# A change to a kernel

A Trainium2 kernel in raw Bass. Each change is traced through the code before it is run; then its result is given, and at the end why.

## The inputs

From the reference program:

~~~python
kernel_name = 'mk_conv_preact_d2_conv_nchw32_r4_a6f6dc'
_drawn_inputs = setup_inputs
def setup_inputs(seed: int=0):
    np.random.seed(seed)
    _w = jnp.asarray
    def _rec_inputs():
        import jax
        import jax.numpy as jnp
        _gk = jax.random.key(seed)
        x = -0.0003482 + 1 * jax.random.normal(jax.random.fold_in(_gk, 1), (16, 32, 48, 48), jnp.float32)
        return x
    x = _rec_inputs()
    def _L0_conv_setup():
        import jax, jax.numpy as jnp
        import numpy as np
        K = 9
        PAD = 4
        N_OUT, C_IN = (32, 32)
        def _gaussian_kernels(weight, k):
            sx, sy = (weight[..., 0], weight[..., 1])
            rad = weight[..., 2] / 180.0 * jnp.pi
            c, s = (jnp.cos(rad), jnp.sin(rad))
            sx2, sy2 = (sx * sx, sy * sy)
            a = c * c * sx2 + s * s * sy2
            b = c * s * (sx2 - sy2)
            d = s * s * sx2 + c * c * sy2
            det = a * d - b * b
            ia, ib, id_ = (d / det, -b / det, a / det)
            ax = jnp.arange(k, dtype=jnp.float32) - k // 2
            xx = ax[None, :]
            yy = ax[:, None]
            q = ia[..., None, None] * (xx * xx) + 2.0 * ib[..., None, None] * (xx * yy) + id_[..., None, None] * (yy * yy)
            ker = jnp.exp(-0.5 * q)
            return ker / jnp.sum(ker, axis=(-2, -1), keepdims=True)
        key = jax.random.key(seed)
        k1, k2, k3, k4, k5 = jax.random.split(key, 5)
        x = jax.random.normal(k1, (16, C_IN, 48, 48), jnp.float32)
        sx = jax.random.uniform(k2, (N_OUT, C_IN), jnp.float32, 0.2, 4.0)
        sy = jax.random.uniform(k3, (N_OUT, C_IN), jnp.float32, 0.2, 4.0)
        th = jax.random.uniform(k4, (N_OUT, C_IN), jnp.float32, 0.0, 2.0 * np.pi)
        weight = jnp.stack([sx, sy, th], axis=-1)
        bias = jax.random.normal(k5, (N_OUT,), jnp.float32) * 0.01
        return {'x': x, 'weight': weight, 'bias': bias}
    _L0_conv_all = _L0_conv_setup()
    _L0_conv_in = {k: v for k, v in _L0_conv_all.items() if k in ('weight', 'bias')}
    del _L0_conv_all
    def _L1_conv_setup():
        import jax, jax.numpy as jnp
        import numpy as np
        key = jax.random.key(seed)
        k1, k2 = jax.random.split(key)
        x = jax.random.normal(k1, (8, 32, 63, 63), dtype=jnp.float32)
        weight = jax.random.normal(k2, (32, 32, 5, 5), dtype=jnp.float32)
        return {'x': x, 'weight': weight}
    _L1_conv_all = _L1_conv_setup()
    _L1_conv_in = {k: v for k, v in _L1_conv_all.items() if k in ('weight',)}
    del _L1_conv_all
    return {'x': x, 'L0_conv_weight': _L0_conv_in['weight'], 'L0_conv_bias': _L0_conv_in['bias'], 'L1_conv_weight': _L1_conv_in['weight']}
def setup_inputs(seed=0):
    import zlib
    import numpy as np
    out = dict(_drawn_inputs(seed))
    spreads = {}
    factors = {'L0_conv_bias': 8.0}
    for name, (base, spread) in spreads.items():
        noise = np.random.default_rng([zlib.crc32(name.encode()), seed]).standard_normal(out[name].shape)
        drawn = base * np.exp(spread * noise) if base else spread * noise
        out[name] = jnp.asarray(drawn.astype(out[name].dtype))
    for name, factor in factors.items():
        out[name] = (out[name] * factor).astype(out[name].dtype)
    return out
~~~

## The kernel

This version passes the check below.

~~~python
from contextlib import ExitStack
import numpy as np
import concourse.bass as bass
from concourse import mybir
ALU = mybir.AluOpType
ACT = mybir.ActivationFunctionType
AX_X = mybir.AxisListType.X
F32 = mybir.dt.float32
F16 = mybir.dt.float16
BF16 = mybir.dt.bfloat16
I32 = mybir.dt.int32
RMAX = bass.bass_isa.ReduceOp.max
P = 128
B, C, H, W = 16, 32, 48, 48
RB = P // C
T = H // RB
IMG = 2
NP = B // IMG
PAIR = T * IMG * W
GROUPS = 16
N_GROUP = (C // GROUPS) * H * W
U = W // 3
OUTN = T * IMG * U
STREAMS = (1, 2, 0, 3, 4)
K1, K2 = 9, 5
PAD1 = 4
G1, G2 = 3, 2
KB1, KB2 = 3, 2
U1, U2 = U + G1 - 1, U + G2 - 1
W1 = 3 * (U1 - 1) + 5
W2 = W + 4
R1, R2 = T * IMG, (T + 1) * IMG
X_SCALE = 64.0
W1_SCALE = 4096.0
W2_SCALE = 8192.0
G_FACTOR = (0.5, -0.5, 1 / 6, 1 / 6, 1.0)
EPS = 1e-5
ROUND = 12582912.0
TWO_PI = 6.2831850
NE = KB1 * RB
SPOS = {j: i + 1 for i, j in enumerate((3, 1, 2, 0, 4))}
PRESUM = (1, 2, 0, 4)
W2SRC = (5, 6, 0, 11, 0)
W2COUNT = (2, 4, 6, 8, 9)
SMALL = 10
XDMA, ZDMA = RB, 6
def table_constants():
    kr = np.arange(P)[:, None] // C
    e = np.arange(NE)[None, :]
    yy = (RB * (e // RB) - e % RB + kr - PAD1).astype(np.float32)
    mask = np.where(np.abs(yy) <= PAD1, 0.0, -1e30).astype(np.float32)
    grp = (np.arange(P) % C) // (C // GROUPS)
    gm = (grp[:, None] == grp[None, :]).astype(np.float32) / np.float32(N_GROUP)
    return np.concatenate([yy, yy * yy, mask, gm], axis=1).astype(np.float32)
def build(nc, x, w0, bias, w1, tables, out):
    with ExitStack() as ctx:
        def sb(name, shape, dt=F32):
            return ctx.enter_context(nc.sbuf_tensor(name, shape, dt))
        def sem(name):
            return ctx.enter_context(nc.semaphore(name))
        X = sb("X", [P, NP * PAIR])
        P1 = sb("P1", [P, R1, W1])
        Z = sb("Z", [P, R2, W])
        P2 = sb("P2", [P, R2, W2])
        pre = {1: sb("pre1", [P, 4, R1 * U1]), 2: sb("pre2", [P, 4, R2 * U2])}
        s32 = {1: sb("s32_1", [P, 5, R1 * U1]), 2: sb("s32_2", [P, 5, R2 * U2])}
        hi = {1: sb("hi1", [P, 5, R1, U1], F16), 2: sb("hi2", [P, 5, R2, U2], F16)}
        lo = {1: sb("lo1", [P, 5, R1, U1], F16), 2: sb("lo2", [P, 5, R2, U2], F16)}
        wh = {1: sb("wh1", [P, 5, G1 * KB1 * P], F16), 2: sb("wh2", [P, 5, G2 * KB2 * P], F16)}
        wl = {1: sb("wl1", [P, 5, G1 * KB1 * P], F16), 2: sb("wl2", [P, 5, G2 * KB2 * P], F16)}
        m1b = {1: sb("m1b1", [P, OUTN]), 2: sb("m1b2", [P, OUTN])}
        psum_ = {1: sb("ps1", [P, OUTN]), 2: sb("ps2", [P, OUTN])}
        pdif = {1: sb("pd1", [P, OUTN]), 2: sb("pd2", [P, OUTN])}
        osc = {1: sb("osc1", [P, 4]), 2: sb("osc2", [P, 4])}
        bias_c = {1: sb("bias1", [P, 1]), 2: sb("bias2", [P, 1])}
        warm = sb("warm", [P, 1])
        junk = sb("junk", [P, 2, T * W], BF16)
        sums = {1: sb("sums1", [P, 4]), 2: sb("sums2", [P, 4])}
        mom = {1: sb("mom1", [P, 2, IMG]), 2: sb("mom2", [P, 2, IMG])}
        msq = {1: sb("msq1", [P, IMG]), 2: sb("msq2", [P, IMG])}
        var = {1: sb("var1", [P, IMG]), 2: sb("var2", [P, IMG])}
        vare = {1: sb("vare1", [P, IMG]), 2: sb("vare2", [P, IMG])}
        std = {1: sb("std1", [P, IMG]), 2: sb("std2", [P, IMG])}
        rcp = {1: sb("rcp1", [P, IMG]), 2: sb("rcp2", [P, IMG])}
        gsc = {1: sb("gsc1", [P, IMG]), 2: sb("gsc2", [P, IMG])}
        gof = {1: sb("gof1", [P, IMG]), 2: sb("gof2", [P, IMG])}
        tab = sb("tab", [P, 3 * NE + P])
        yy_t, yy2_t, mask_t = (tab[:, i * NE:(i + 1) * NE] for i in range(3))
        group_t = tab[:, 3 * NE:3 * NE + P]
        prm = sb("prm", [P, C, 3])
        turn = sb("turn", [P, 2, C])
        rnd = sb("rnd", [P, 2, C])
        rnd2 = sb("rnd2", [P, 2, C])
        frac = sb("frac", [P, 2, C])
        sc = sb("sc", [P, 2, C])
        scq = sb("scq", [P, 2, C])
        wq = sb("wq", [P, 2, C])
        q = sb("q", [P, 16, C])
        bt = sb("bt", [P, NE, C])
        ca = pre[2][:, :, 0:NE * C]
        ak = sb("ak", [P, 4, C])
        arg = sb("arg", [P, K1, NE * C])
        ker = arg
        gt = sb("gt", [P, 5, G1 * NE * C])
        ksg = sb("ksg", [P, G1, C])
        ksum = sb("ksum", [P, C])
        krec = sb("krec", [P, C])
        rs = sb("rs", [P, 5, C])
        NW2 = KB2 * RB
        stage = sb("stage", [P, C, NW2 * K2])
        g2t = sb("g2t", [P, 8, NW2, C])
        wmax = sb("wmax", [P, 1])
        wall = sb("wall", [P, 1])
        wclamp = sb("wclamp", [P, 1])
        wpow = sb("wpow", [P, 1], I32)
        winv = sb("winv", [P, 1], I32)
        wsj = sb("wsj", [P, 4])
        banks = ctx.enter_context(nc.psum_tensor("banks", [P, 8, 512], F32))
        BANK = {1: (0, 1, 2, 3, 4), 2: (5, 6, 0, 1, 2)}
        STAT = {1: banks[:, 7, 0:4], 2: banks[:, 7, 4:8]}
        x_loaded = sem("x_loaded")
        tab_loaded = sem("tab_loaded")
        prm_loaded = sem("prm_loaded")
        bias_loaded = sem("bias_loaded")
        stage_loaded = sem("stage_loaded")
        z_loaded = sem("z_loaded")
        stored = sem("stored")
        pads_zero = sem("pads_zero")
        stage_zero = sem("stage_zero")
        consts_set = sem("consts_set")
        sums_done = {1: sem("sums1_done"), 2: sem("sums2_done")}
        stat_mm = {1: sem("stat1_mm"), 2: sem("stat2_mm")}
        small = {1: sem("small1"), 2: sem("small2")}
        std_done = {1: sem("std1_done"), 2: sem("std2_done")}
        norm_done = {1: sem("norm1_done"), 2: sem("norm2_done")}
        pre_done = {1: sem("pre1_done"), 2: sem("pre2_done")}
        s_done = {1: sem("s1_done"), 2: sem("s2_done")}
        hi_done = {1: sem("hi1_done"), 2: sem("hi2_done")}
        lo_done = {1: sem("lo1_done"), 2: sem("lo2_done")}
        conv_mm = {1: sem("conv1_mm"), 2: sem("conv2_mm")}
        m1_read = {1: sem("m1_read1"), 2: sem("m1_read2")}
        mid_done = {1: sem("mid1_done"), 2: sem("mid2_done")}
        res_done = {1: sem("res1_done"), 2: sem("res2_done")}
        out_done = {1: sem("out1_done"), 2: sem("out2_done")}
        dve_w = sem("dve_w")
        pool_w = sem("pool_w")
        sin_done = sem("sin_done")
        exp_done = sem("exp_done")
        wh1_done = sem("wh1_done")
        wl1_done = sem("wl1_done")
        wh2_done = sem("wh2_done")
        wl2_done = sem("wl2_done")
        wmax_done = sem("wmax_done")
        def pair(n):
            return X[:, bass.ds(n * PAIR, PAIR)]
        def image(n, i):
            return pair(n).rearrange("p (t m x) -> p t m x", t=T, m=IMG)[:, :, i, :]
        def cols(n, v):
            return pair(n).rearrange("p (r u v) -> p (r u) v", u=U, v=3)[:, :, v]
        USED = {1: {0: (1, U1), 1: (1, U1 - 1), 2: (1, U1 - 1), 3: (0, U1), 4: (0, U1 - 1)},
                2: {0: (0, U2), 1: (0, U2), 2: (0, U2), 3: (0, U2), 4: (0, U2 - 1)}}
        NU = {1: U1, 2: U2}
        def dcol(c, k, j):
            lo_, hi_ = USED[c][j]
            return (P1 if c == 1 else P2)[:, :, 3 * lo_ + k:3 * (hi_ - 1) + k + 1:3]
        def tiles(buf, c, i, j):
            lo_, hi_ = USED[c][j]
            return buf[c][:, i, :].rearrange("p (r u) -> p r u", u=NU[c])[:, :, lo_:hi_]
        def half(buf, c, j):
            lo_, hi_ = USED[c][j]
            if j == 3 and c == 1:
                lo_, hi_ = 1, U1 - 1
            return buf[c][:, j, :, lo_:hi_]
        def full(c, j):
            if j == 3 and c == 1:
                return tiles(s32, 1, 3, 1)
            return tiles(s32, c, j, j)
        def tap2(k):
            return stage[:, :, :].rearrange("p o (e j) -> p e o j", j=K2)[:, :, :, K2 - 1 - k]
        def W2PARTS(j):
            return {0: ((0, tap2(0), 1), (1, tap2(3), 1)),
                    1: ((0, g2t[:, 1, :, :], 2), (1, g2t[:, 2, :, :], 2)),
                    2: ((0, g2t[:, 3, :, :], 3), (1, g2t[:, 4, :, :], 3)),
                    3: ((0, g2t[:, 7, :, :], 3), (1, g2t[:, 6, :, :], 3)),
                    4: ((0, tap2(2), 0),)}[j]
        block = ctx.enter_context(nc.Block())
        def wait(eng, s, v):
            if isinstance(v, int) and v <= 0:
                return
            eng.wait_ge(s, v)
        MARK = {}
        def pre_sum(nce, eng, c, n, i):
            j = PRESUM[i]
            a, b, op = ((1, 2, ALU.add), (1, 2, ALU.subtract), (0, 2, ALU.subtract), (4, 2, ALU.subtract))[i]
            if i == 0:
                eng.wait_ge(norm_done[c], IMG * (n + 1))
                wait(eng, s_done[c], 5 * n)
            nce.tensor_tensor(tiles(pre, c, i, j), dcol(c, a, j), dcol(c, b, j), op).then_inc(pre_done[c], 1)
        def addressed(eng):
            eng.nop(nofuse=True)
            eng.wait_ge(consts_set, 1)
        @block.sync
        def _(sp):
            def rows(dram, n):
                return dram[bass.ds(n * IMG, IMG)].rearrange("m c (t k) x -> k c t m x", k=RB)
            def load(n):
                for k in range(RB):
                    dst = pair(n)[k * C:(k + 1) * C].rearrange("p (t m x) -> p t m x", t=T, m=IMG)
                    sp.dma_start(dst, rows(x, n)[k]).then_inc(x_loaded, 16)
            def store(n):
                sp.wait_ge(out_done[2], 5 * n + 5)
                for k in range(RB):
                    src = pair(n)[k * C:(k + 1) * C].rearrange("p (t m x) -> p t m x", t=T, m=IMG)
                    sp.dma_start(rows(out, n)[k], src).then_inc(stored, 16)
            def shift(n):
                RW = IMG * W
                zf = Z[:, :, :].rearrange("p r x -> p (r x)")
                src = pair(n)
                sp.wait_ge(out_done[1], 5 * n + 5)
                wait(sp, norm_done[2], n)
                sp.dma_start(zf[C:P, 0:PAIR], src[0:P - C, :]).then_inc(z_loaded, 16)
                sp.dma_start(zf[0:C, RW:RW + PAIR], src[P - C:P, :]).then_inc(z_loaded, 16)
                ends = ((0, 0, 1), (1, T, H - 2), (2, T, H - 3), (3, T, 2))
                for k, t, r in ends:
                    kr, tr = r % RB, r // RB
                    sp.dma_start(zf[k * C:(k + 1) * C, t * RW:(t + 1) * RW],
                                 src[kr * C:(kr + 1) * C, tr * RW:(tr + 1) * RW]).then_inc(z_loaded, 16)
            PER = XDMA * 16
            for k in range(2):
                sp.dma_start(prm[k * C:(k + 1) * C], w0.rearrange("o c j -> c o j")).then_inc(prm_loaded, 16)
            load(0)
            sp.wait_ge(stage_zero, 1)
            for k in range(RB):
                sp.dma_start(stage[k * C:(k + 1) * C, :, k * K2:k * K2 + K2 * K2],
                             w1.rearrange("o c i j -> c o (i j)")).then_inc(stage_loaded, 16)
            for k in range(RB):
                sp.dma_start(bias_c[1][k * C:(k + 1) * C, :], bias.rearrange("(o i) -> o i", i=1)).then_inc(bias_loaded, 16)
            sp.wait_ge(x_loaded, PER)
            load(1)
            sp.wait_ge(x_loaded, 2 * PER)
            load(2)
            def step(n, prefetch, last=False):
                if prefetch:
                    sp.wait_ge(x_loaded, PER * (n + 3))
                    load(n + 3)
                if not last:
                    shift(n)
                if not (isinstance(n, int) and n == 0):
                    store(n - 1)
            step(0, True)
            step(1, True)
            with sp.Fori(2, NP - 3) as n:
                step(n, True)
            step(NP - 3, False)
            step(NP - 2, False)
            step(NP - 1, False)
            step(NP, False, last=True)
            sp.wait_ge(stored, 16 * RB * NP)
        @block.vector
        def _(dve):
            count = [0]
            def done(ins):
                count[0] += 1
                ins.then_inc(dve_w, 1)
            def stage_end():
                dve.wait_ge(dve_w, count[0])
            tt, ts, stt = nc.vector.tensor_tensor, nc.vector.tensor_scalar, nc.vector.scalar_tensor_tensor
            def angles():
                dve.wait_ge(prm_loaded, 16 * RB)
                done(ts(turn[:, 0, :], prm[:, :, 2], 1.0 / 360.0, None, ALU.mult))
                done(ts(turn[:, 1, :], prm[:, :, 2], 1.0 / 360.0, 0.25, ALU.mult, ALU.add))
                stage_end()
                done(ts(rnd[:, :, :], turn[:, :, :], ROUND, None, ALU.add))
                stage_end()
                done(ts(rnd2[:, :, :], rnd[:, :, :], -ROUND, None, ALU.add))
                stage_end()
                done(tt(frac[:, :, :], turn[:, :, :], rnd2[:, :, :], ALU.subtract))
                MARK["angle"] = count[0]
            def covariance():
                mul = ALU.mult
                done(tt(wq[:, 0, :], prm[:, :, 0], prm[:, :, 0], mul))
                done(tt(wq[:, 1, :], prm[:, :, 1], prm[:, :, 1], mul))
                dve.wait_ge(sin_done, 1)
                done(tt(scq[:, :, :], sc[:, :, :], sc[:, :, :], mul))
                done(tt(q[:, 0, :], sc[:, 0, :], sc[:, 1, :], mul))
                stage_end()
                done(tt(q[:, 1, :], scq[:, 1, :], wq[:, 0, :], mul))
                done(tt(q[:, 2, :], scq[:, 0, :], wq[:, 1, :], mul))
                done(tt(q[:, 3, :], scq[:, 0, :], wq[:, 0, :], mul))
                done(tt(q[:, 4, :], scq[:, 1, :], wq[:, 1, :], mul))
                done(tt(q[:, 5, :], wq[:, 0, :], wq[:, 1, :], ALU.subtract))
                stage_end()
                done(tt(q[:, 6, :], q[:, 1, :], q[:, 2, :], ALU.add))
                done(tt(q[:, 7, :], q[:, 3, :], q[:, 4, :], ALU.add))
                done(tt(q[:, 8, :], q[:, 0, :], q[:, 5, :], mul))
                stage_end()
                done(tt(q[:, 9, :], q[:, 6, :], q[:, 7, :], mul))
                done(tt(q[:, 10, :], q[:, 8, :], q[:, 8, :], mul))
                stage_end()
                done(tt(q[:, 11, :], q[:, 9, :], q[:, 10, :], ALU.subtract))
                stage_end()
                done(nc.vector.reciprocal(q[:, 12, :], q[:, 11, :]))
                stage_end()
                done(stt(q[:, 13, :], q[:, 7, :], -0.5, q[:, 12, :], mul, mul))
                done(tt(q[:, 14, :], q[:, 8, :], q[:, 12, :], mul))
                done(stt(q[:, 15, :], q[:, 6, :], -0.5, q[:, 12, :], mul, mul))
                stage_end()
            def exponents():
                mul = ALU.mult
                dve.wait_ge(tab_loaded, 16)
                def rows(v):
                    return v.unsqueeze(2).to_broadcast([P, NE, C])
                def chans(v):
                    return v.unsqueeze(1).to_broadcast([P, NE, C])
                cc = arg[:, PAD1, :].rearrange("p (e o) -> p e o", o=C)
                done(tt(cc, rows(yy2_t), chans(q[:, 15, :]), mul))
                done(tt(bt[:, :, :], rows(yy_t), chans(q[:, 14, :]), mul))
                for k in range(1, 5):
                    done(ts(ak[:, k - 1, :], q[:, 13, :], float(k * k), None, mul))
                stage_end()
                done(tt(cc, cc, rows(mask_t), ALU.add))
                stage_end()
                for k in range(1, 5):
                    done(tt(ca[:, k - 1, :].rearrange("p (e o) -> p e o", o=C), cc, chans(ak[:, k - 1, :]), ALU.add))
                stage_end()
                btf = bt[:, :, :].rearrange("p e o -> p (e o)")
                taps = iter(range(K1))
                def next_exponent():
                    t = next(taps, None)
                    if t == PAD1:
                        t = next(taps)
                    if t is not None:
                        k = t - PAD1
                        done(stt(arg[:, t, :], btf, float(k), ca[:, abs(k) - 1, :], mul, ALU.add))
                        if t % 3 == 2:
                            MARK["exponents", t // 3] = count[0]
                small_stats(1, 0, fill=next_exponent)
                for _ in range(K1):
                    next_exponent()
            def tap(k):
                return ker[:, :, :].rearrange("p (g k) e -> p g k e", k=3)[:, :, k, :]
            def gtv(i):
                return gt[:, i, :].rearrange("p (g e) -> p g e", g=G1)
            def kernel_sums():
                for g in range(G1):
                    dve.wait_ge(exp_done, g + 1)
                    done(tt(gtv(0)[:, g], tap(0)[:, g], tap(2)[:, g], ALU.add))
                    stage_end()
                    done(tt(gtv(1)[:, g], gtv(0)[:, g], tap(1)[:, g], ALU.add))
                    stage_end()
                    done(nc.vector.tensor_reduce(ksg[:, g, :], gtv(1)[:, g].rearrange("p (r o) -> p o r", o=C), AX_X, ALU.add))
                stage_end()
                done(tt(ksg[:, 0, :], ksg[:, 0, :], ksg[:, 1, :], ALU.add))
                stage_end()
                done(tt(ksum[:, :], ksg[:, 0, :], ksg[:, 2, :], ALU.add))
                stage_end()
                done(nc.vector.reciprocal(krec[:, :], ksum[:, :]))
                stage_end()
                for j in STREAMS:
                    done(ts(rs[:, j, :], krec[:, :], W1_SCALE * G_FACTOR[j], None, ALU.mult))
                stage_end()
            def kernel_stream(k):
                mul = ALU.mult
                j = STREAMS[k]
                if j == 2:
                    done(tt(gtv(2), tap(1), gtv(0), ALU.subtract))
                    stage_end()
                if j == 3:
                    done(stt(gtv(4), tap(1), 2.0, tap(0), mul, ALU.add))
                    stage_end()
                    done(stt(gtv(3), tap(2), 4.0, gtv(4), mul, ALU.add))
                    stage_end()
                src = {0: tap(0), 4: tap(2)}.get(j)
                if src is None:
                    done(tt(gt[:, j, :].rearrange("p (r o) -> p r o", o=C),
                            gt[:, j, :].rearrange("p (r o) -> p r o", o=C),
                            rs[:, j, :].unsqueeze(1).to_broadcast([P, G1 * NE, C]), mul))
                else:
                    for g in range(G1):
                        done(tt(gt[:, j, g * NE * C:(g + 1) * NE * C].rearrange("p (e o) -> p e o", o=C),
                                src[:, g, :].rearrange("p (e o) -> p e o", o=C),
                                rs[:, j, :].unsqueeze(1).to_broadcast([P, NE, C]), mul))
                MARK["scaled", k] = count[0]
            def layer2_largest():
                dve.wait_ge(stage_loaded, 16 * RB)
                done(nc.vector.tensor_reduce(wmax[:, :], stage[:, :, :].rearrange("p o e -> p (o e)"), AX_X, ALU.max,
                                             apply_absolute_value=True))
                MARK["largest2"] = count[0]
            def layer2_scale():
                dve.wait_ge(wmax_done, 1)
                done(ts(wclamp[:, :], wall[:, :], 1e-30, None, ALU.max))
                stage_end()
                done(ts(wpow[:, :], wclamp[:, :].bitcast(I32), 0x7F800000, None, ALU.bitwise_and))
                stage_end()
                done(ts(winv[:, :], wpow[:, :], -1.0, float(0x7F000000), ALU.mult, ALU.add))
                for f, v in enumerate((1.0, -1.0, 2.0, 4.0)):
                    done(ts(osc[2][:, f:f + 1], wpow[:, :].bitcast(F32), v / (X_SCALE * W2_SCALE), None, ALU.mult))
                stage_end()
                for f, v in enumerate((1.0, 0.5, -0.5, 1 / 6)):
                    done(ts(wsj[:, f:f + 1], winv[:, :].bitcast(F32), v * W2_SCALE, None, ALU.mult))
                stage_end()
                MARK["scale2"] = count[0]
            def low_layer2():
                m = 0
                for k in range(5):
                    j = STREAMS[k]
                    dve.wait_ge(pool_w, W2SRC[k])
                    for g, src, f in W2PARTS(j):
                        m += 1
                        dve.wait_ge(wh2_done, m)
                        sl = slice(g * NW2 * C, (g + 1) * NW2 * C)
                        stt(wl[2][:, j, sl].rearrange("p (e o) -> p e o", o=C), src, wsj[:, f:f + 1],
                            wh[2][:, j, sl].rearrange("p (e o) -> p e o", o=C), ALU.mult, ALU.subtract).then_inc(wl2_done, 1)
            def small_stats(c, n, fill=lambda: None):
                dve.wait_ge(stat_mm[c], n + 1)
                wait(dve, norm_done[c], IMG * n)
                nc.vector.tensor_copy(mom[c][:, :, :].rearrange("p a b -> p (a b)"), STAT[c]).then_inc(small[c], 1)
                mean, ex2 = mom[c][:, 0, :], mom[c][:, 1, :]
                at = SMALL * n
                fill()
                dve.wait_ge(small[c], at + 1)
                stt(msq[c][:, :], mean, -1.0, mean, ALU.mult, ALU.mult).then_inc(small[c], 1)
                fill()
                dve.wait_ge(small[c], at + 2)
                tt(var[c][:, :], ex2, msq[c][:, :], ALU.add).then_inc(small[c], 1)
                fill()
                dve.wait_ge(small[c], at + 3)
                ts(vare[c][:, :], var[c][:, :], 0.0, EPS, ALU.max, ALU.add).then_inc(small[c], 1)
                fill()
                fill()
                dve.wait_ge(std_done[c], n + 1)
                nc.vector.reciprocal(rcp[c][:, :], std[c][:, :]).then_inc(small[c], 1)
                fill()
                dve.wait_ge(small[c], at + 5)
                stt(msq[c][:, :], vare[c][:, :], 1.0 / (X_SCALE * X_SCALE), rcp[c][:, :], ALU.mult, ALU.mult).then_inc(small[c], 1)
                fill()
                dve.wait_ge(small[c], at + 6)
                tt(var[c][:, :], msq[c][:, :], rcp[c][:, :], ALU.mult).then_inc(small[c], 1)
                fill()
                dve.wait_ge(small[c], at + 7)
                ts(msq[c][:, :], var[c][:, :], -0.5, 1.5, ALU.mult, ALU.add).then_inc(small[c], 1)
                fill()
                dve.wait_ge(small[c], at + 8)
                tt(gsc[c][:, :], msq[c][:, :], rcp[c][:, :], ALU.mult).then_inc(small[c], 1)
                fill()
                dve.wait_ge(small[c], at + 9)
                stt(gof[c][:, :], mean, -1.0, gsc[c][:, :], ALU.mult, ALU.mult).then_inc(small[c], 1)
            def stream3(c, n):
                dve.wait_ge(norm_done[c], IMG * (n + 1))
                wait(dve, lo_done[c], 5 * n)
                tt(tiles(s32, c, 3, 3), dcol(c, 3, 3), dcol(c, 1, 3), ALU.subtract).then_inc(s_done[c], 1)
            def make_stream(c, n, i):
                j = PRESUM[i]
                dve.wait_ge(pre_done[c], 4 * n + i + 1)
                if i == 0:
                    dve.wait_ge(s_done[c], 5 * n + 1)
                a, t_, dst = tiles(s32, c, 3, j), tiles(pre, c, i, j), tiles(s32, c, j, j)
                if j == 1:
                    tt(dst, a, t_, ALU.subtract).then_inc(s_done[c], 1)
                elif j == 2:
                    stt(dst, t_, 3.0, a, ALU.mult, ALU.add).then_inc(s_done[c], 1)
                elif j == 0:
                    stt(dst, t_, 2.0, a, ALU.mult, ALU.add).then_inc(s_done[c], 1)
                else:
                    stt(dst, a, -2.0, t_, ALU.mult, ALU.add).then_inc(s_done[c], 1)
            def low_half(c, n, k):
                j = STREAMS[k]
                dve.wait_ge(hi_done[c], 5 * n + k + 1)
                tt(half(lo, c, j), full(c, j), half(hi, c, j), ALU.subtract).then_inc(lo_done[c], 1)
            def own_stream(c, n, i):
                pre_sum(nc.vector, dve, c, n, i)
                make_stream(c, n, i)
            def product(c, k):
                return banks[:, BANK[c][k], 0:OUTN]
            def middle(c, n):
                dve.wait_ge(conv_mm[c], 5 * n + 2)
                dve.wait_ge(m1_read[c], n + 1)
                wait(dve, res_done[c], 3 * n)
                stt(psum_[c][:, :], product(c, 1), osc[c][:, 0:1], m1b[c][:, :], ALU.mult, ALU.add).then_inc(mid_done[c], 1)
                stt(pdif[c][:, :], product(c, 1), osc[c][:, 1:2], m1b[c][:, :], ALU.mult, ALU.add).then_inc(mid_done[c], 1)
            def add_m0(c, n):
                dve.wait_ge(conv_mm[c], 5 * n + 3)
                dve.wait_ge(res_done[c], 3 * n + 1)
                stt(cols(n, 0), product(c, 2), osc[c][:, 0:1], cols(n, 0), ALU.mult, ALU.add).then_inc(out_done[c], 1)
            def add_m3(c, n):
                dve.wait_ge(conv_mm[c], 5 * n + 4)
                dve.wait_ge(res_done[c], 3 * n + 3)
                stt(cols(n, 1), product(c, 3), osc[c][:, 2:3], cols(n, 1), ALU.mult, ALU.add).then_inc(out_done[c], 1)
                stt(cols(n, 2), product(c, 3), osc[c][:, 3:4], cols(n, 2), ALU.mult, ALU.add).then_inc(out_done[c], 1)
                dve.wait_ge(out_done[c], 5 * n + 1)
                stt(cols(n, 0), product(c, 3), osc[c][:, 0:1], cols(n, 0), ALU.mult, ALU.add).then_inc(out_done[c], 1)
            def add_m4(c, n):
                dve.wait_ge(conv_mm[c], 5 * n + 5)
                dve.wait_ge(out_done[c], 5 * n + 3)
                stt(cols(n, 2), product(c, 4), osc[c][:, 0:1], cols(n, 2), ALU.mult, ALU.add).then_inc(out_done[c], 1)
            angles()
            covariance()
            exponents()
            stream3(1, 0)
            own_stream(1, 0, 0)
            kernel_sums()
            kernel_stream(0)
            low_half(1, 0, 0)
            kernel_stream(1)
            own_stream(1, 0, 1)
            own_stream(1, 0, 2)
            low_half(1, 0, 1)
            kernel_stream(2)
            low_half(1, 0, 2)
            kernel_stream(3)
            low_half(1, 0, 3)
            own_stream(1, 0, 3)
            kernel_stream(4)
            low_half(1, 0, 4)
            layer2_largest()
            dve.wait_ge(consts_set, 1)
            def streams_ahead(c, n):
                stream3(c, n)
                make_stream(c, n, 0)
                make_stream(c, n, 1)
                low_half(c, n, 0)
                make_stream(c, n, 2)
                low_half(c, n, 1)
                make_stream(c, n, 3)
            def step(n, prep, ahead, first=False, last=False):
                if first:
                    small_stats(1, 1)
                if last:
                    stream3(2, n - 1)
                    own_stream(2, n - 1, 0)
                    own_stream(2, n - 1, 1)
                    low_half(2, n - 1, 0)
                    own_stream(2, n - 1, 2)
                    low_half(2, n - 1, 1)
                    own_stream(2, n - 1, 3)
                elif not first:
                    streams_ahead(2, n - 1)
                if not first:
                    for k in range(2, 5):
                        low_half(2, n - 1, k)
                if last:
                    add_m3(2, n - 2)
                    add_m4(2, n - 2)
                if not last:
                    middle(1, n)
                if prep:
                    streams_ahead(1, n + 1)
                if not last:
                    add_m0(1, n)
                if prep:
                    low_half(1, n + 1, 2)
                if not last:
                    add_m3(1, n)
                if prep:
                    low_half(1, n + 1, 3)
                if ahead:
                    small_stats(1, n + 2)
                if not last:
                    add_m4(1, n)
                if prep:
                    low_half(1, n + 1, 4)
                if first:
                    layer2_scale()
                    low_layer2()
                if not last and not prep:
                    small_stats(2, n)
                if not first:
                    middle(2, n - 1)
                    add_m0(2, n - 1)
                if prep:
                    small_stats(2, n)
                if not first and (prep or last):
                    add_m3(2, n - 1)
                    add_m4(2, n - 1)
            step(0, True, True, first=True)
            step(1, True, True)
            with dve.Fori(2, NP - 2) as n:
                step(n, True, True)
            step(NP - 2, True, False)
            step(NP - 1, False, False)
            step(NP, False, False, last=True)
        @block.scalar
        def _(act):
            for k in range(2, RB):
                act.dma_start(prm[k * C:(k + 1) * C], w0.rearrange("o c j -> c o j")).then_inc(prm_loaded, 16)
            act.dma_start(tab[:, :], tables).then_inc(tab_loaded, 16)
            def channel_sums(c, n):
                if c == 1:
                    act.wait_ge(x_loaded, 16 * XDMA * (n + 1))
                else:
                    act.wait_ge(out_done[1], 5 * n + 5)
                wait(act, stat_mm[c], n)
                waste = junk[:, c - 1, :].rearrange("p (t x) -> p t x", t=T)
                for i in range(2 * IMG):
                    if i == 0:
                        wait(act, sums_done[c], 2 * IMG * n)
                        addressed(act)
                    else:
                        act.wait_ge(sums_done[c], 2 * IMG * n + i)
                        addressed(act)
                    nc.scalar.activation(waste, image(n, i % IMG), (ACT.Identity, ACT.Square)[i // IMG],
                                         accum_out=sums[c][:, i:i + 1]).then_inc(sums_done[c], 1)
            def standard_deviation(c, n):
                act.wait_ge(small[c], SMALL * n + 4)
                nc.scalar.activation(std[c][:, :], vare[c][:, :], ACT.Sqrt,
                                     scale=1.0 / (X_SCALE * X_SCALE)).then_inc(std_done[c], 1)
            def normalise1(n):
                act.wait_ge(small[1], SMALL * (n + 1))
                wait(act, s_done[1], 5 * n)
                wait(act, pre_done[1], 4 * n)
                act.wait_ge(pads_zero, 1)
                addressed(act)
                for i in range(IMG):
                    dst = P1[:, :, :].rearrange("p (t m) x -> p t m x", m=IMG)[:, :, i, PAD1:PAD1 + W]
                    nc.scalar.activation(dst, image(n, i), ACT.Identity, bias=gof[1][:, i:i + 1],
                                         scale=gsc[1][:, i:i + 1]).then_inc(norm_done[1], 1)
            def normalise2(n):
                act.wait_ge(small[2], SMALL * (n + 1))
                act.wait_ge(z_loaded, ZDMA * 16 * (n + 1))
                wait(act, s_done[2], 5 * n)
                wait(act, pre_done[2], 4 * n)
                for i in range(IMG):
                    src = Z[:, :, :].rearrange("p (t m) x -> p t m x", m=IMG)[:, :, i, :]
                    dst = P2[:, :, :].rearrange("p (t m) x -> p t m x", m=IMG)[:, :, i, :]
                    for d0, d1, ds_, s0, s1, ss in ((1, 1 + W, 1, 0, W, 1), (0, W2, W2 - 1, 1, 3, 1),
                                                    (W + 1, W + 3, 1, W - 2, W - 4, -1)):
                        ins = nc.scalar.activation(dst[:, :, d0:d1:ds_], src[:, :, s0:s1:ss], ACT.Identity,
                                                   bias=gof[2][:, i:i + 1], scale=gsc[2][:, i:i + 1])
                    ins.then_inc(norm_done[2], 1)
            def high_half(c, n, k):
                j = STREAMS[k]
                act.wait_ge(s_done[c], 5 * n + SPOS[j])
                wait(act, conv_mm[c], 5 * n + k + 1 - 5)
                nc.scalar.copy(half(hi, c, j), full(c, j)).then_inc(hi_done[c], 1)
            def read_m1(c, n):
                act.wait_ge(conv_mm[c], 5 * n + 1)
                wait(act, mid_done[c], 2 * n)
                nc.scalar.activation(m1b[c][:, :], banks[:, BANK[c][0], 0:OUTN], ACT.Identity,
                                     bias=bias_c[c][:, 0:1], scale=osc[c][:, 0:1]).then_inc(m1_read[c], 1)
            def high_kernel(k):
                j = STREAMS[k]
                act.wait_ge(dve_w, MARK["scaled", k])
                nc.scalar.copy(wh[1][:, j, :], gt[:, j, :]).then_inc(wh1_done, 1)
            def high_layer2():
                for k in range(5):
                    j = STREAMS[k]
                    act.wait_ge(pool_w, W2SRC[k])
                    act.wait_ge(dve_w, MARK["scale2"])
                    for g, src, f in W2PARTS(j):
                        ins = nc.scalar.mul(wh[2][:, j, g * NW2 * C:(g + 1) * NW2 * C].rearrange("p (e o) -> p e o", o=C),
                                            src, wsj[:, f:f + 1])
                        ins.then_inc(wh2_done, 1)
            act.wait_ge(dve_w, MARK["angle"])
            nc.scalar.activation(sc[:, :, :], frac[:, :, :], ACT.Sin, scale=TWO_PI).then_inc(sin_done, 1)
            channel_sums(1, 0)
            standard_deviation(1, 0)
            act.wait_ge(consts_set, 1)
            nc.scalar.activation(warm[:, :], bias_c[2][:, :], ACT.Exp)
            normalise1(0)
            for g in range(3):
                act.wait_ge(dve_w, MARK["exponents", g])
                nc.scalar.activation(ker[:, 3 * g:3 * g + 3, :], arg[:, 3 * g:3 * g + 3, :], ACT.Exp).then_inc(exp_done, 1)
            high_half(1, 0, 0)
            channel_sums(1, 1)
            high_kernel(0)
            high_kernel(1)
            high_half(1, 0, 1)
            high_half(1, 0, 2)
            high_kernel(2)
            high_half(1, 0, 3)
            high_kernel(3)
            high_half(1, 0, 4)
            high_kernel(4)
            act.wait_ge(bias_loaded, 16 * RB)
            def step(n, prep, ahead, first=False, last=False):
                if first:
                    standard_deviation(1, 1)
                if not first:
                    normalise2(n - 1)
                if prep:
                    normalise1(n + 1)
                if not first:
                    high_half(2, n - 1, 0)
                    high_half(2, n - 1, 1)
                if not last:
                    read_m1(1, n)
                if not first:
                    for k in range(2, 5):
                        high_half(2, n - 1, k)
                if ahead:
                    channel_sums(1, n + 2)
                if prep:
                    for k in range(4):
                        high_half(1, n + 1, k)
                if ahead:
                    standard_deviation(1, n + 2)
                if prep:
                    high_half(1, n + 1, 4)
                if not last:
                    channel_sums(2, n)
                if not last and not prep:
                    standard_deviation(2, n)
                if first:
                    high_layer2()
                if not first:
                    read_m1(2, n - 1)
                if prep:
                    standard_deviation(2, n)
            step(0, True, True, first=True)
            step(1, True, True)
            with act.Fori(2, NP - 2) as n:
                step(n, True, True)
            step(NP - 2, True, False)
            step(NP - 1, False, False)
            step(NP, False, False, last=True)
        @block.gpsimd
        def _(pool):
            nc.gpsimd.memset(stage[:, :, :], 0.0).then_inc(stage_zero, 1)
            nc.gpsimd.memset(P1[:, :, :], 0.0).then_inc(pads_zero, 1)
            for f, v in enumerate((1.0, -1.0, 2.0, 4.0)):
                nc.gpsimd.memset(osc[1][:, f:f + 1], v / (X_SCALE * W1_SCALE))
            nc.gpsimd.memset(bias_c[2][:, :], 0.0).then_inc(consts_set, 1)
            tt, ts = nc.gpsimd.tensor_tensor, nc.gpsimd.tensor_scalar
            count = [0]
            def done(ins):
                count[0] += 1
                ins.then_inc(pool_w, 1)
            def stage_end():
                pool.wait_ge(pool_w, count[0])
            def layer2_taps():
                marks = [0] * 5
                done(tt(g2t[:, 0, :, :], tap2(0), tap2(2), ALU.add))
                done(tt(g2t[:, 2, :, :], tap2(3), tap2(4), ALU.add))
                done(tt(g2t[:, 4, :, :], tap2(4), tap2(3), ALU.subtract))
                done(ts(g2t[:, 7, :, :], tap2(1), 2.0, None, ALU.mult))
                stage_end()
                done(tt(g2t[:, 1, :, :], g2t[:, 0, :, :], tap2(1), ALU.add))
                done(tt(g2t[:, 3, :, :], tap2(1), g2t[:, 0, :, :], ALU.subtract))
                stage_end()
                done(tt(g2t[:, 5, :, :], g2t[:, 7, :, :], tap2(0), ALU.add))
                done(ts(g2t[:, 0, :, :], tap2(2), 4.0, None, ALU.mult))
                stage_end()
                done(tt(g2t[:, 7, :, :], g2t[:, 5, :, :], g2t[:, 0, :, :], ALU.add))
                stage_end()
                done(ts(g2t[:, 5, :, :], tap2(4), 2.0, None, ALU.mult))
                stage_end()
                done(tt(g2t[:, 6, :, :], g2t[:, 5, :, :], tap2(3), ALU.add))
                assert count[0] == W2SRC[3], count[0]
            def pre_sums(c, n):
                for i in range(4):
                    pre_sum(nc.gpsimd, pool, c, n, i)
            def low_kernel(k):
                j = STREAMS[k]
                pool.wait_ge(wh1_done, k + 1)
                tt(wl[1][:, j, :], gt[:, j, :], wh[1][:, j, :], ALU.subtract).then_inc(wl1_done, 1)
            def residual(c, n):
                for i, (v, src) in enumerate(((0, psum_), (1, pdif), (2, psum_))):
                    if i == 0:
                        pool.wait_ge(mid_done[c], 2 * n + 1)
                        if c == 1:
                            pool.wait_ge(norm_done[1], IMG * (n + 1))
                        else:
                            pool.wait_ge(z_loaded, ZDMA * 16 * (n + 1))
                            pool.wait_ge(sums_done[2], 2 * IMG * (n + 1))
                    if i == 1:
                        pool.wait_ge(mid_done[c], 2 * n + 2)
                    addressed(pool)
                    tt(cols(n, v), cols(n, v), src[c][:, :], ALU.add).then_inc(res_done[c], 1)
            pool.wait_ge(pads_zero, 1)
            for k in range(5):
                low_kernel(k)
            def step(n, prep, first=False, last=False):
                if not first and not last:
                    pre_sums(2, n - 1)
                if prep:
                    pre_sums(1, n + 1)
                if not last:
                    residual(1, n)
                if first:
                    pool.wait_ge(dve_w, MARK["largest2"])
                    nc.gpsimd.partition_all_reduce(wall[:, :], wmax[:, :], P, RMAX).then_inc(wmax_done, 1)
                    layer2_taps()
                if not first:
                    residual(2, n - 1)
            step(0, True, first=True)
            step(1, True)
            with pool.Fori(2, NP - 1) as n:
                step(n, True)
            step(NP - 1, False)
            step(NP, False, last=True)
        @block.tensor
        def _(pe):
            KB = {1: KB1, 2: KB2}
            G = {1: G1, 2: G2}
            def stats(c, n):
                pe.wait_ge(sums_done[c], 2 * IMG * (n + 1))
                nc.tensor.matmul(STAT[c], group_t, sums[c][:, :], start=True, stop=True).then_inc(stat_mm[c], 1)
            def spans(c, j, g, b):
                if c == 2:
                    return (0, R1), (IMG * b, IMG * b + R1), (0, U)
                rows_out = ((IMG, R1), (0, R1), (0, R1 - IMG))[b]
                rows_in = ((0, R1 - IMG), (0, R1), (IMG, R1))[b]
                u0 = 1 if g == 0 and j != 4 else 0
                u1 = U - 1 if g == G1 - 1 and j != 0 else U
                return rows_out, rows_in, (u0, u1)
            def conv_stream(c, n, k, first=False):
                j = STREAMS[k]
                groups = 1 if (c == 2 and j == 4) else G[c]
                steps = [(g, b) for g in range(groups) for b in range(KB[c])]
                steps.sort(key=lambda gb: gb != ((1, 1) if c == 1 else (0, 0)))
                dst = banks[:, BANK[c][k], 0:OUTN].rearrange("p (r u) -> p r u", u=U)
                parts = ((wh, hi), (wh, lo), (wl, hi))
                for part, (wbuf, xbuf) in enumerate(parts):
                    if part == 0:
                        pe.wait_ge(hi_done[c], 5 * n + k + 1)
                        if first:
                            pe.wait_ge(wh1_done, k + 1)
                    if part == 1:
                        pe.wait_ge(lo_done[c], 5 * n + k + 1)
                    if part == 2 and first:
                        pe.wait_ge(wl1_done, k + 1)
                    for i, (g, b) in enumerate(steps):
                        block_at = b if c == 1 else KB2 - 1 - b
                        at = (g * KB[c] + block_at) * P
                        (o0, o1), (i0, i1), (u0, u1) = spans(c, j, g, b)
                        ins = nc.tensor.matmul(dst[:, o0:o1, u0:u1], wbuf[c][:, j, at:at + P],
                                               xbuf[c][:, j, i0:i1, g + u0:g + u1],
                                               start=(part == 0 and i == 0),
                                               stop=(part == 2 and i == len(steps) - 1))
                ins.then_inc(conv_mm[c], 1)
            def bank_free(c, n, k, final=False):
                if c == 1:
                    if k < 3:
                        wait(pe, out_done[2], 5 * (n - 2) + (1, 4, 5)[k])
                        if isinstance(n, int) and n == 1:
                            pe.wait_ge(*((m1_read[1], 1), (mid_done[1], 2), (out_done[1], 1))[k])
                    else:
                        wait(pe, out_done[1], 5 * (n - 1) + (4, 5)[k - 3])
                elif k == 0:
                    wait(pe, m1_read[2], n)
                elif k == 1:
                    wait(pe, mid_done[2], 2 * n)
                elif final:
                    pe.wait_ge(out_done[2], 5 * (n - 1) + (1, 4, 5)[k - 2])
                elif k == 2:
                    pe.wait_ge(m1_read[1], n + 2)
                elif k == 3:
                    pe.wait_ge(mid_done[1], 2 * (n + 2))
                else:
                    pe.wait_ge(out_done[1], 5 * (n + 1) + 1)
            def step(n, prep, ahead, first=False, last=False):
                if not last:
                    for k in range(5):
                        bank_free(1, n, k)
                        conv_stream(1, n, k, first)
                        if k == 0 and isinstance(n, int) and n == 1:
                            stats(2, 0)
                        if k == 3 and ahead:
                            stats(1, n + 2)
                if not first:
                    for k in range(5):
                        if isinstance(n, int) and n == 1:
                            parts = W2COUNT[k]
                            pe.wait_ge(wh2_done, parts)
                            pe.wait_ge(wl2_done, parts)
                        bank_free(2, n - 1, k, final=last)
                        conv_stream(2, n - 1, k)
                        if not last and k == (2 if prep else 1):
                            stats(2, n)
            pe.wait_ge(tab_loaded, 16)
            stats(1, 0)
            stats(1, 1)
            step(0, True, True, first=True)
            step(1, True, True)
            with pe.Fori(2, NP - 2) as n:
                step(n, True, True)
            step(NP - 2, True, False)
            step(NP - 1, False, False)
            step(NP, False, False, last=True)
def kernel(x, L0_conv_weight, L0_conv_bias, L1_conv_weight):
    import concourse.bacc as bacc
    from concourse.bass_utils import run_bass_kernel_spmd
    nc = bacc.Bacc("TRN2", target_bir_lowering=False, num_devices=1)
    arrays = {
        "x": np.ascontiguousarray(x),
        "w0": np.ascontiguousarray(L0_conv_weight),
        "bias": np.ascontiguousarray(L0_conv_bias),
        "w1": np.ascontiguousarray(L1_conv_weight),
        "tables": table_constants(),
    }
    args = [nc.dram_tensor(f"in_{k}", a.shape, mybir.dt.from_np(a.dtype), kind="ExternalInput").ap()
            for k, a in arrays.items()]
    out = nc.dram_tensor("out", (B, C, H, W), F32, kind="ExternalOutput").ap()
    build(nc, *args, out)
    r = run_bass_kernel_spmd(nc, [{f"in_{k}": a for k, a in arrays.items()}], core_ids=[0])
    return r.results[0]["out"]
~~~

## The check

Each version is built for the chip and then run in the instruction-level simulator with its race detector on. The run must end, and the outputs must be finite and agree with the reference within bounds. A version can fail by a data race, a semaphore race, a deadlock, NaN or inf, wrong values, a read of memory that it has not written, or a refusal by the build. The simulator fills memory that was never written with NaN and refuses most reads of bytes that still belong to an earlier tile. The race detector takes semaphore waits and drains, with what follows from them, as order. Queue order serves between TensorE's matmuls and transposes, except in the row-tile case below; on another engine it does not order a compute instruction's write after an earlier compute instruction's read, whatever the distance. It also counts as data races, when nothing orders them, two engines on one PSUM bank and 32-partition quadrant, reads included; two matmuls from different row tiles of one tiling mode into one bank and quadrant; and two Pool instructions in which different Q7 cores both read or both write the same 16 partitions, the cores being counted from each operand's start partition. A wait on an engine's compute instruction covers its earlier compute instructions. Most reads of SBUF or PSUM bytes last written under another tensor's name are refused, padding included.

## Change 1, to the kernel above

~~~diff
--- before.py
+++ after.py
@@ -511,8 +511,8 @@
             low_half(1, 0, 3)
             own_stream(1, 0, 3)
             kernel_stream(4)
+            small_stats(1, 1)
             low_half(1, 0, 4)
-            layer2_largest()
             dve.wait_ge(consts_set, 1)
             def streams_ahead(c, n):
                 stream3(c, n)
@@ -522,17 +522,17 @@
                 make_stream(c, n, 2)
                 low_half(c, n, 1)
                 make_stream(c, n, 3)
+            def streams_alone(c, n):
+                stream3(c, n)
+                own_stream(c, n, 0)
+                own_stream(c, n, 1)
+                low_half(c, n, 0)
+                own_stream(c, n, 2)
+                low_half(c, n, 1)
+                own_stream(c, n, 3)
             def step(n, prep, ahead, first=False, last=False):
-                if first:
-                    small_stats(1, 1)
                 if last:
-                    stream3(2, n - 1)
-                    own_stream(2, n - 1, 0)
-                    own_stream(2, n - 1, 1)
-                    low_half(2, n - 1, 0)
-                    own_stream(2, n - 1, 2)
-                    low_half(2, n - 1, 1)
-                    own_stream(2, n - 1, 3)
+                    streams_alone(2, n - 1)
                 elif not first:
                     streams_ahead(2, n - 1)
                 if not first:
@@ -543,7 +543,9 @@
                     add_m4(2, n - 2)
                 if not last:
                     middle(1, n)
-                if prep:
+                if first:
+                    streams_alone(1, 1)
+                elif prep:
                     streams_ahead(1, n + 1)
                 if not last:
                     add_m0(1, n)
@@ -553,13 +555,12 @@
                     add_m3(1, n)
                 if prep:
                     low_half(1, n + 1, 3)
-                if ahead:
-                    small_stats(1, n + 2)
                 if not last:
                     add_m4(1, n)
                 if prep:
                     low_half(1, n + 1, 4)
                 if first:
+                    layer2_largest()
                     layer2_scale()
                     low_layer2()
                 if not last and not prep:
@@ -567,6 +568,8 @@
                 if not first:
                     middle(2, n - 1)
                     add_m0(2, n - 1)
+                if ahead:
+                    small_stats(1, n + 2)
                 if prep:
                     small_stats(2, n)
                 if not first and (prep or last):
@@ -671,10 +674,9 @@
             high_kernel(3)
             high_half(1, 0, 4)
             high_kernel(4)
+            standard_deviation(1, 1)
             act.wait_ge(bias_loaded, 16 * RB)
             def step(n, prep, ahead, first=False, last=False):
-                if first:
-                    standard_deviation(1, 1)
                 if not first:
                     normalise2(n - 1)
                 if prep:
@@ -690,12 +692,8 @@
                 if ahead:
                     channel_sums(1, n + 2)
                 if prep:
-                    for k in range(4):
+                    for k in range(5):
                         high_half(1, n + 1, k)
-                if ahead:
-                    standard_deviation(1, n + 2)
-                if prep:
-                    high_half(1, n + 1, 4)
                 if not last:
                     channel_sums(2, n)
                 if not last and not prep:
@@ -704,6 +702,8 @@
                     high_layer2()
                 if not first:
                     read_m1(2, n - 1)
+                if ahead:
+                    standard_deviation(1, n + 2)
                 if prep:
                     standard_deviation(2, n)
             step(0, True, True, first=True)
@@ -772,7 +772,7 @@
             def step(n, prep, first=False, last=False):
                 if not first and not last:
                     pre_sums(2, n - 1)
-                if prep:
+                if prep and not first:
                     pre_sums(1, n + 1)
                 if not last:
                     residual(1, n)
@@ -855,8 +855,8 @@
                         conv_stream(1, n, k, first)
                         if k == 0 and isinstance(n, int) and n == 1:
                             stats(2, 0)
-                        if k == 3 and ahead:
-                            stats(1, n + 2)
+                    if first:
+                        stats(1, n + 2)
                 if not first:
                     for k in range(5):
                         if isinstance(n, int) and n == 1:
@@ -865,6 +865,8 @@
                             pe.wait_ge(wl2_done, parts)
                         bank_free(2, n - 1, k, final=last)
                         conv_stream(2, n - 1, k)
+                        if k == 2 and ahead:
+                            stats(1, n + 2)
                         if not last and k == (2 if prep else 1):
                             stats(2, n)
             pe.wait_ge(tab_loaded, 16)
~~~

### Trace

1. The hunks, in order.
 - DVE prologue: `small_stats(1, 1)` is put before `low_half(1, 0, 4)`, and `layer2_largest()` leaves. Touches mom/msq/var/gsc[1], bank 7, `small[1]`, `dve_w`.
 - DVE: `streams_alone` is factored out of the last step's body, and `small_stats(1, 1)` leaves step 0.
 - DVE step 0: `streams_alone(1, 1)` replaces `streams_ahead(1, 1)`. Touches pre[1], `pre_done[1]`.
 - DVE: `small_stats(1, n + 2)` leaves the place before `add_m4(1, n)`.
 - DVE step 0: `layer2_largest()` now stands before `layer2_scale()`.
 - DVE: `small_stats(1, n + 2)` now follows `add_m0(2, n - 1)`, just before `small_stats(2, n)`.
 - ACT: `standard_deviation(1, 1)` goes to the prologue.
 - ACT: the five `high_half(1, n + 1, k)` become contiguous, and `standard_deviation(1, n + 2)` leaves.
 - ACT: it returns after `read_m1(2, n - 1)`, hence after `channel_sums(2, n)`.
 - Pool: no `pre_sums(1, 1)` in step 0.
 - PE: `stats(1, n + 2)` leaves k == 3 of conv 1; in step 0 it follows all five streams.
 - PE: otherwise it follows `conv_stream(2, n - 1, 2)`, directly before `stats(2, n)`.

2. Prologue `small_stats(1, 1)`. Its waits are `stat_mm[1] >= 2` (PE issues stats(1,0) and stats(1,1) first), `norm_done[1] >= 2` (normalise1(0)), small[1] 11 to 19, and `std_done[1] >= 2`. ACT reaches `standard_deviation(1, 1)` after `high_kernel(4)`, which needs MARK scaled 4. DVE sets that mark in `kernel_stream(4)`, ahead of small_stats. `high_half(1, 0, 4)` needs s_done 5, given by `own_stream(1, 0, 3)`. Nothing on ACT's path there needs `low_half(1, 0, 4)`, so there is no cycle.

3. `streams_alone(1, 1)`. stream3 waits norm_done[1] >= 4 and lo_done[1] >= 5; ACT's normalise1(1) needs small[1] 20, s_done 5 and pre_done 4, all produced in the prologue. Is pre[1] overwritten while still read? `wait(eng, s_done[c], 5 * n)` gives s_done >= 5, which covers the readers of trip 0. Each make_stream then waits pre_done 5, 6, 7, 8. Two engines raise pre_done[1], now DVE up to 8, Pool from 9. Pool's step 1 calls pre_sums(1,2), whose i == 0 waits norm_done 6 and s_done 10; s_done 10 comes from DVE after it has waited pre_done 8. The increments are ordered.

4. `layer2_largest()` later. Its `done` count is still taken before MARK["largest2"] is read, because the gpsimd body is written after the vector body. Pool waits for that mark after residual(1,0); residual needs mid_done 1 and 2 from `middle(1, 0)`, earlier on DVE. `layer2_scale` then waits wmax_done, which Pool supplies. That runs through.

5. Step 0 on PE. conv streams (1,0,0..4), then stats(1,2) waits sums_done[1] >= 12. ACT gives it in channel_sums(1,2), which needs stat_mm[1] >= 2 and x_loaded for pair 2. The bank 7 write of stats(1,2) follows DVE's read in small_stats(1,1), since `standard_deviation(1, 1)` waits small[1] >= 14 and precedes channel_sums(1,2) on ACT. This pair is ordered by semaphores.

6. Counts of stats. Prologue 0 and 1; step 0 gives 2; step 1 gives 3; loop n = 2..5 gives 4..7; steps 6 and 7 have ahead False. Eight in all, as needed. DVE's small_stats(1, ·) and ACT's standard_deviation(1, ·) give eight each as well.

7. Cycle check, middle trip n = 2. PE's stats(1,4) waits sums_done[1] >= 20, from channel_sums(1,4), ahead of the five high_half(1,3,k). DVE's small_stats(1,4) waits conv_mm[2] 8 through add_m0(2,1), then stat_mm[1] >= 5; ACT's standard_deviation(1,4) stands after read_m1(2,1), which needs conv_mm[2] 6. stats(2,2) needs sums_done[2] >= 12, hence out_done[1] >= 15, from add_m4(1,2). DVE's add_m4(1,2) no longer has small_stats ahead of it. No cycle appears. With the last steps having ahead False, they keep their order apart from the factored helper.

8. Bank 7. `STAT = {1: banks[:, 7, 0:4], 2: banks[:, 7, 4:8]}`: both groups live in one bank across all four quadrants. The Trainium skill's page on PSUM says a TensorE write and a VectorE read in one bank and quadrant collide even at disjoint columns. What keeps PE's stats(2, n) away from DVE's copy of STAT[1] in small_stats(1, n + 2)?

9. Before the change: copy, small[1], ACT's standard_deviation(1, n + 2), then channel_sums(2, n), then sums_done[2], then stats(2, n). The chain ran through ACT's order. After the change channel_sums(2, n) stands before standard_deviation(1, n + 2), so sums_done[2] = 4(n + 1) says nothing about the copy.

10. First instance, n = 0. DVE's `tensor_copy(mom[1]…, STAT[1])` for small_stats(1, 2) waits `stat_mm[1] >= 3` and norm_done[1] >= 4. PE's stats(2, 0) stands in step 1 after conv_stream(1, 1, 0) and waits sums_done[2] >= 4. conv_stream(1,1,0) waits hi_done[1] 6 and lo_done[1] 6, both raised before low_layer2 and so before the copy. bank_free(1, 1, 0) waits m1_read[1] >= 1, early too. So the copy does not precede stats(2,0). Does stats(2,0) precede the copy? It raises stat_mm[2], which DVE reads only afterwards in small_stats(2, 0); stat_mm[1] 3 comes from the earlier stats(1,2). low_layer2's waits are on pool_w and wh2_done, neither downstream of stats(2,0). The two are unordered both ways.

11. Steady instance, n = 1. PE issues stats(1, 3), which raises stat_mm[1] to 4, then at once stats(2, 1) once sums_done[2] is 8. DVE's copy starts on stat_mm[1] >= 4. The write of bank 7 columns 4:8 and the read of columns 0:4 can coincide. Nothing waits between them, and every trip to n = 5 repeats this.

12. The reverse pair: DVE's copy of STAT[2] for n against PE's stats(1, n + 3). ACT's standard_deviation(2, n) waits small[2] and ends step n, and channel_sums(1, n + 3) follows in step n + 1. This side stays ordered.

13. Weighing. No cycle, unwritten read or illegal operand turned up, and values would likely stay right in order of arithmetic. The broken chain on bank 7 is present on every schedule as an unordered pair of two engines, first at stats(2,0) against the STAT[1] copy of small_stats(1,2). The forecast is a data race as a PSUM bank conflict.

Verdict before the run: it fails with a data race (chance of passing: 4 in 100).

### Result

The version failed with a data race.

~~~text
PsumBankConflict: PSUM bank conflict (core 0): DVE READ(banks) and the earlier PE WRITE(banks) both use PSUM bank 7, partitions 0-31, and nothing orders them: the earlier instruction is PE instruction #166 and engine DVE is only synchronized with PE instructions through #138.
Prior Instruction I-2293 :  PE Matmult wait:S[sums2_done]>=4 out=[dt.float32@banks_set+3588:[[4096, 128], [1, 4]]] in=[dt.float32@sums2_set:[[4, 128], [1, 4]], dt.float32@tab_set+36:[[164, 128], [1, 128]]] start_tensor_calc=True stop_tensor_calc=True tile_size=(128, 128) tile_position=(0, 0)  update:S[stat2_mm]++1
Current Instruction I-573 : DVE TensorCopy wait:S[norm1_done]>=4 out=[dt.float32@mom1_set:[[4, 128], [1, 4]]] in=[dt.float32@banks_set+3584:[[4096, 128], [1, 4]]]  update:S[small1]++1
~~~

## Trying a fix

Step 10 found this fault: PE's matmul waiting `sums2_done` >= 4 is stats(2, 0), writing offset 3588; DVE's copy at 3584, waiting `norm1_done` >= 4, is small_stats(1, 2)'s. Step 11's trips match. PE must wait for each copy's `small[1]` increment.

~~~diff
--- before.py
+++ after.py
@@ -855,4 +855,5 @@
                         conv_stream(1, n, k, first)
                         if k == 0 and isinstance(n, int) and n == 1:
+                            pe.wait_ge(small[1], SMALL * 2 + 1)
                             stats(2, 0)
                     if first:
@@ -868,4 +869,5 @@
                         if k == 2 and ahead:
                             stats(1, n + 2)
+                            pe.wait_ge(small[1], SMALL * (n + 2) + 1)
                         if not last and k == (2 if prep else 1):
                             stats(2, n)
~~~

The copy's own increment brings small[1] to 21 for trip 0 and 10(n + 2) + 1 afterwards, so each stats(2, n) follows its STAT[1] read. The copy needs only stats(1, n + 2) and conv streams already issued, so no cycle closes. Steps without `ahead` get no new wait; there channel_sums(2, n) follows the preceding step's standard_deviation(1, n + 1). Later small[1] increments follow the counted ones. The remaining risk is a fault that the first report hid. Chance of passing: 90 in 100.

The patched version passed the check.

The run confirms that the two PE waits clear the report, and they cure the fault; neither wait was run alone, and the patched version was not run on a chip. It gives up an overlap: `conv_stream(2, n - 1, 3)` is queued behind the copy that follows `add_m0(2, n - 1)`. "PE must wait" is too strong: the rule asks for order, not its direction. "the preceding step's standard_deviation(1, n + 1)" fails at n = 7: the last one stands in step 5. "The copy needs only" names PE's part alone: the copy also waits for `norm_done[1]` and, through the DVE instructions ahead of it, for ACT and Pool, and by the code none of these waits for the PE instructions held back.

## Why change 1 failed

The deciding rule, that two engines on one PSUM bank and quadrant need order even at disjoint columns, comes from the message and the Trainium skill's PSUM page. Before the change, ACT's `standard_deviation(1, n + 2)` stood ahead of `channel_sums(2, n)` and so held `stats(2, n)` behind the copy. That page measures `PSUM_COLLISION` and mostly wrong data for colliding readers, so a chip can be harmed when the two overlap.

The trace in hindsight. Steps 8 to 10 decided it and hold. Step 13's "values would likely stay right in order of arithmetic" fits a run without overlap; the Trainium skill's PSUM page says that colliding readers mostly get wrong data, so it need not hold on a chip when the two overlap. The message confirms one direction of step 10: nothing puts `stats(2, 0)` before the copy. The other direction rests on step 10's reading of the waits ahead of `stats(2, 0)` and on the message, which names that write as the earlier instruction: had a wait held it behind the copy, it could not have come first. The steady pair of step 11, `stats(2, 1)` against the copy for `small_stats(1, 3)`, is the same fault by the code, though the message does not name it; the second wait of the patched version is there for it.

To carry over. When a PSUM access, or an instruction through which its order runs, is moved, list every pair of accesses by two engines to one PSUM bank and 32-partition quadrant, disjoint columns included, and check that semaphore waits or drains, with what follows from them, still order each pair in one direction or the other.
